# A change to a kernel

A Trainium2 kernel in raw Bass. Each change is traced through the code before it is run; then its result is given, and at the end why.

## The inputs

From the reference program:

~~~python
kernel_name = 'mk_audio_tower_d2_tok_audfeat256_r4_16f496'
~~~

The reference program's inputs, by name, type and shape:

~~~text
x: float32 [64, 375, 16]
L0_tok_W: float32 [64, 256]
L0_tok_b: float32 [64]
L0_tok_gamma: float32 [64]
L0_tok_beta: float32 [64]
L0_attn_Wq: float32 [64, 64]
L0_attn_bq: float32 [64]
L0_attn_Wk: float32 [64, 64]
L0_attn_bk: float32 [64]
L0_attn_Wv: float32 [64, 64]
L0_attn_bv: float32 [64]
L0_attn_Wl: float32 [64, 64]
L0_attn_bl: float32 [64]
L0_attn_gamma: float32 [64]
L0_attn_beta: float32 [64]
L0_ffn_router_w: float32 [32, 64]
L0_ffn_router_b: float32 [32]
L0_ffn_W1: float32 [32, 64, 16]
L0_ffn_b1: float32 [32, 16]
L0_ffn_W2: float32 [32, 16, 64]
L0_ffn_b2: float32 [32, 64]
L1_attn_kw1: float32 [64, 64]
L1_attn_kb1: float32 [64]
L1_attn_kw2: float32 [32, 64]
L1_attn_kb2: float32 [32]
L1_attn_qw1: float32 [64, 64]
L1_attn_qb1: float32 [64]
L1_attn_qw2: float32 [32, 64]
L1_attn_qb2: float32 [32]
L1_attn_vw: float32 [64, 64]
L1_attn_vb: float32 [64]
L1_ffn_sW1: float32 [64, 64]
L1_ffn_sb1: float32 [64]
L1_ffn_sW2: float32 [64, 128]
L1_ffn_sb2: float32 [128]
L1_ffn_sW3: float32 [128, 64]
L1_ffn_sb3: float32 [64]
L1_ffn_eW1: float32 [4, 64, 128]
L1_ffn_eb1: float32 [4, 128]
L1_ffn_eW2: float32 [4, 128, 64]
L1_ffn_eb2: float32 [4, 64]
L1_ffn_eW3: float32 [4, 64, 64]
L1_ffn_eb3: float32 [4, 64]
L1_ffn_gW: float32 [64, 4]
L1_ffn_gb: float32 [4]
~~~

## The kernel

This version passes the check below. Parts that the changes do not touch are left out, as marked.

~~~python
from contextlib import ExitStack
import numpy as np
import concourse.bass as bass
from concourse import mybir
B, SEQ, FEAT = 64, 375, 16
PATCH, STRIDE, D = 16, 8, 64
TOK = (SEQ - PATCH) // STRIDE + 1
BLOCKS = TOK + PATCH // STRIDE - 1
P = 128
HALVES = P // D
HB = B // HALVES
CHUNKS = 4
CB = HB // CHUNKS
CW = CB * TOK
PADW = CW + D - TOK
CJ = CB // 2
TT = 60
NT = CW // (2 * TT)
NE, NH = 32, 16
MT = NE * NH // P
KP = 32
SH1, SH2, EH1, EH2, EX = 64, 128, 128, 64, 4
BANKS = 8
BIG = 2.0 ** 100
EPS = 1e-5
PI = float(np.float32(np.pi))
F32 = mybir.dt.float32
F32R = mybir.dt.float32r
BF16 = mybir.dt.bfloat16
ALU = mybir.AluOpType
ACT = mybir.ActivationFunctionType
LN_EXP = "natural_log_exp_and_others"
AX = mybir.AxisListType
PACK = [
    ("tokW", P), ("center", P), ("tokb", 1), ("tokg", 1), ("tokbeta", 1),
    ("mean", P), ("Wq", P), ("Wk", P), ("Wv", P), ("Wl", P), ("bq", 1), ("bk", 1), ("bv", 1), ("bl", 1),
    ("bng", 1), ("bnb", 1), ("avg", P), ("ident", P),
    ("router", HALVES * NE), ("routerb", HALVES * NE), ("rank", HALVES * NE),
    ("W1", MT * P), ("M1", MT * P), ("W2", MT * D), ("B2", HALVES * P),
    ("kw1", P), ("qw1", P), ("kw2", P), ("qw2", P), ("vw", P), ("vb", CB * D), ("causal", TOK),
    ("kb1", 1), ("qb1", 1), ("kb2", 1), ("qb2", 1), ("fold", 1), ("sbias", 1),
    ("gW", HALVES * EX), ("gb", HALVES * EX), ("grank", HALVES * EX),
    ("sW1", P), ("sW2", HALVES * P), ("sW3", D), ("eW1", EX * P), ("eW2", EX * D),
    ("eW3", 2 * D), ("eB3", P), ("gsel", HALVES * 2 * P),
    ("sb1", 1), ("sb2", 1), ("sb3", 1), ("eb1", EX), ("eb2", 2),
]
COL, WIDTH = {}, dict(PACK)
_at = 0
for _n, _w in PACK:
    COL[_n] = _at
    _at += _w
PACKW = _at
CUT1 = COL["mean"]
CUT2 = COL["router"]
HID_ACT, HID_DVE = (0, 1, 3, 5, 6), (2, 4, 7)
GT_AT, GATES_IN = 3, ((), (0, 1), (2,), (3,))
E1_ACT = ((0, 1, 3, 4, 5, 7), (0, 2, 4, 6), (0, 2, 4, 6), (0, 2, 4, 6))
RELU_ACT = 2
LG_BEHIND, LG_AT = 3, 1
BN_AFTER = 1
OH_AT = 4
AHEAD = 2
def live(c):
    return 0 <= c < CHUNKS
def psum_plan():
    plan, uses, drains, release, count = {}, [0] * BANKS, [0] * BANKS, [0] * BANKS, 0
    readers = {"k": 2}
    def fill(tile, hold=8):
        nonlocal count
        b = release.index(min(release))
        after = drains[b] + readers.get(tile[0], 1)
        plan[tile] = (b, uses[b], drains[b], after)
        uses[b] += 1
        drains[b] = after
        release[b] = count + hold
        count += 1
    fill("setup", 1)
    for s in range(CHUNKS + 9):
        for tile, behind, hold in (("tok", 0, 12), ("var0", 1, 4), ("cen1", 2, 12), ("var1", 3, 4), ("q", 4, 4),
                                   ("k", 4, 5), ("s", 5, 7), ("v", 5, 5), ("pta", 7, 5), ("ptb", 7, 5),
                                   ("pv", 8, 5), ("wl", 9, 5)):
            if live(s - behind):
                fill((tile, s - behind), hold)
    for c in range(CHUNKS):
        if c == BN_AFTER:
            fill("bn1", 4)
        fill(("cen2", c), 12)
    for s in range(CHUNKS + 4):
        for tile, behind, hold in (("lg", LG_BEHIND, 7), ("var2", 1, 3)):
            if live(s - behind) and (tile, s - behind) != ("lg", CHUNKS - 1):
                fill((tile, s - behind), hold)
    for c in range(CHUNKS + 6):
        if live(c):
            for i in range(HALVES * MT):
                if c == 0 and i == 0:
                    fill(("oh", 0, 0), 4), fill(("oh", 0, 1), 4)
                fill(("hid", c, i))
                if c == 0 and i == max(LG_AT, AHEAD - 1):
                    fill(("lg", CHUNKS - 1), 7)
                if i == OH_AT and live(c + 1):
                    fill(("oh", c + 1, 0), 6), fill(("oh", c + 1, 1), 6)
        if live(c - 1):
            fill(("moe", c - 1), 6)
        if live(c - 2):
            fill(("cen3", c - 2), 16)
        if live(c - 3):
            fill(("var3", c - 3), 4)
        if live(c - 6):
            fill(("q1", c - 6), 6)
        if live(c - 5):
            fill(("k1", c - 5), 6)
        if c == 7:
            fill(("v3", 0), 5)
    for c in range(CHUNKS):
        fill(("k2", c)), fill(("q2", c))
    for c in range(1, CHUNKS):
        fill(("v3", c), 5)
    for s in range(CHUNKS + 4):
        for tile, behind, hold in (("st", 0, 4), ("ret", 1, 4), ("cen4", 2, 9), ("var4", 3, 3), ("s1", 4, 4)):
            if tile == "s1" and s == 4:
                fill("gate", 12)
            if live(s - behind):
                fill((tile, s - behind), hold)
    for c in range(CHUNKS):
        fill(("s2a", c)), fill(("s2b", c))
    for c in range(CHUNKS + 1):
        if live(c):
            for i in range(HALVES * EX):
                fill(("e1", c, i))
                if i == GT_AT:
                    for g in GATES_IN[c]:
                        fill(("gt", g), 8)
        if c:
            for i in (0, 2):
                fill(("e2", c - 1, i)), fill(("e2", c - 1, i + 1)), fill(("g", c - 1, i)), fill(("g", c - 1, i + 1))
            fill(("fin", c - 1))
    return plan
def audio_tower_kernel(nc, xblk, wpack, out):
    plan = psum_plan()
    each = range(CHUNKS)
    with ExitStack() as ctx:
        def sb(name, *free, dt=F32):
            return ctx.enter_context(nc.sbuf_tensor(name, [P, *free], dt))
        def sem(name):
            return ctx.enter_context(nc.semaphore(name))
        bank = [ctx.enter_context(nc.psum_tensor(f"bank{i}", [P, 512], F32)) for i in range(BANKS)]
        filled = [sem(f"filled{i}") for i in range(BANKS)]
        drained = [sem(f"drained{i}") for i in range(BANKS)]
        GT = CHUNKS * NT * HALVES
        W = sb("W", PACKW)
        X = sb("X", CHUNKS, HALVES, CB, BLOCKS)
        tokW = sb("tokW_centred", 2 * D + 1)
        eps = sb("eps", 1)
        sq = sb("sq", CHUNKS, CW)
        lnv = sb("lnv", CHUNKS, CW)
        rstd = sb("rstd", CHUNKS, CW)
        z = sb("z", CHUNKS, CW)
        h0 = sb("h0", CHUNKS, CW)
        x1 = sb("x1", CHUNKS, PADW)
        q = sb("q", CHUNKS, PADW)
        diag = sb("diag", CHUNKS, CB, HALVES, TOK)
        v = sb("v", CHUNKS, CJ, HALVES, D)
        mx = sb("mx", CHUNKS, CB)
        e = sb("e", CHUNKS, PADW)
        rsum = sb("rsum", CHUNKS, CB)
        rinv = sb("rinv", CHUNKS, CB)
        pT = sb("pT", CHUNKS, CB, 2, TOK)
        stats = sb("stats", CHUNKS, 6)
        bn = sb("bn", 12)
        h01 = sb("h01", CHUNKS, CW)
        x2 = sb("x2", CHUNKS, PADW)
        lmx = sb("lmx", CHUNKS, NT * HALVES)
        first = sb("first", CHUNKS, NT * HALVES, NE)
        onehot = sb("onehot", 2, NT, HALVES, 2, NE, dt=BF16)
        xs = sb("xs", 2, HALVES, CHUNKS, CW, dt=F32R)
        ident_b = sb("ident_b", P, dt=BF16)
        ident_r = sb("ident_r", P, dt=F32R)
        w1s = sb("w1s", 2, MT, P, dt=F32R)
        e1s = sb("e1s", 2, EX, P, dt=F32R)
        center_r = sb("center_r", P, dt=F32R)
        b2s = sb("b2s", HALVES, P, dt=F32R)
        b3s = sb("b3s", P, dt=F32R)
        gsel = sb("gsel", 4, P, dt=F32R)
        hid = sb("hid", 2, HALVES * MT, CW)
        gl = sb("gl", GT, EX)
        ga = sb("ga", GT, EX)
# ... lines 187 to 205 left out
        def w(name, lo=0, n=None, rows=slice(0, P)):
            n = WIDTH[name] if n is None else n
            return W[rows, COL[name] + lo:COL[name] + lo + n]
# ... lines 209 to 211 left out
        CONSTANTS = 9
# ... lines 213 to 229 left out
        def ps(tile, rows=slice(0, P), n=CW):
            return bank[plan[tile][0]][rows, 0:n]
        def claim(pe, tile):
            b, use, before, _ = plan[tile]
            if use:
                pe.wait_ge(drained[b], before)
        def full(tile):
            return filled[plan[tile][0]]
        def arrived(eng, tile):
            b, use, _, _ = plan[tile]
            eng.wait_ge(filled[b], use + 1)
        def free(tile):
            return drained[plan[tile][0]]
        def evacuated(eng, tile):
            b, _, _, after = plan[tile]
            eng.wait_ge(drained[b], after)
        def y_wait(eng, c):
            eng.wait_ge(*((y_ready, c + 1) if c < RELU_ACT else (y2_ready, c - RELU_ACT + 1)))
# ... lines 248 to 250 left out
        def _(sp):
# ... lines 252 to 256 left out
            for r in range(2):
                for c in each:
                    n = CHUNKS * r + c
                    if r:
                        arrived(sp, ("hid", c, HALVES * MT - 1))
                    for part, src, ready, count in ((0, xh, xh_ready, n + 1), (1, xl, xl_ready[c], r + 1)):
                        sp.wait_ge(ready, count)
# ... lines 264 to 273 left out
        def _(pe):
            mm = nc.tensor.matmul
            def centre(i, src, c):
                t = (f"cen{i}", c)
                claim(pe, t)
                mm(ps(t), w("center"), src[:, c, 0:CW], start=True, stop=True).then_inc(full(t), 1)
            def centre_parts(i, c):
                t = (f"cen{i}", c)
                pe.wait_ge(weights_split, SPLITS)
                pe.wait_ge(hlo_ready, c + 1)
                claim(pe, t)
                mm(ps(t), center_r[:, :], hh[:, c, :], start=True, stop=False)
                mm(ps(t), center_r[:, :], hlo[:, c, :], start=False, stop=True).then_inc(full(t), 1)
            def variance(i, c):
                pe.wait_ge(sq_ready[i], c + 1)
                t = (f"var{i}", c)
                claim(pe, t)
                mm(ps(t), w("mean"), sq[:, c, :], start=True, stop=True).then_inc(full(t), 1)
            def values(t, x, weight):
                claim(pe, t)
                c = t[1]
                for b in range(CB):
                    j, s = b // 2, b % 2
                    last = mm(bank[plan[t][0]][half[s], j * P:j * P + P], x[:, c, b * TOK:b * TOK + D],
                              w(weight), start=True, stop=True)
                last.then_inc(full(t), 1)
            def products(t, stationary, diagonal):
                claim(pe, t)
                c = t[1]
                for b in range(CB):
                    j, s = b // 2, b % 2
                    last = mm(bank[plan[t][0]][half[s], 2 * j * TOK:2 * (j + 1) * TOK],
                              stationary[:, c, b * TOK:b * TOK + D], diagonal[:, c, b, :, :], start=True, stop=True)
                last.then_inc(full(t), 1)
            def weighted_values(t, pairs):
                claim(pe, t)
                c = t[1]
                for j in range(CJ):
                    for h in range(HALVES):
                        last = mm(bank[plan[t][0]][half[h], 2 * j * TOK:2 * (j + 1) * TOK],
                                  v[:, c, j, h, :], pairs[:, c, HALVES * j + h, :, :], start=True, stop=True)
                last.then_inc(full(t), 1)
# ... lines 316 to 379 left out
            def router_logits(c):
                t = ("lg", c)
                pe.wait_ge(w_loaded[2], 16)
                evacuated(pe, ("cen2", c))
                claim(pe, t)
                for i in range(2 * NT):
                    u, r = i // 2, i % 2
                    last = mm(bank[plan[t][0]][half[r], u * HALVES * NE:(u + 1) * HALVES * NE],
                              x2[:, c, i * TT:i * TT + D], w("router"), start=True, stop=True)
                last.then_inc(full(t), 1)
            for s in range(CHUNKS + 4):
                if live(s):
                    y_wait(pe, s)
                    mm(ps(("cen2", s)), w("center"), hl[:, s, 0:CW], start=False, stop=True).then_inc(full(("cen2", s)), 1)
                if 0 <= s - LG_BEHIND < CHUNKS - 1:
                    router_logits(s - LG_BEHIND)
                if live(s - 1):
                    variance(2, s - 1)
            def one_hot_rows(c):
                pe.wait_ge(oh_ready, c + 1)
                for h in range(HALVES):
                    t = ("oh", c, h)
                    claim(pe, t)
                    for u in range(NT):
                        last = mm(bank[plan[t][0]][half[1], 2 * u * TT:2 * (u + 1) * TT],
                                  onehot[:, c % 2, u, h].rearrange("p i e -> p (i e)"),
                                  ident_b[:, :].rearrange("p (s t) -> p s t", s=2)[:, :, 0:TT], start=True, stop=True)
                    last.then_inc(full(t), 1)
            def hidden(c, i):
                t = ("hid", c, i)
                claim(pe, t)
                mm(ps(t), w1s[:, 0, i % MT, :], xs[:, 0, i // MT, c, :], start=True, stop=False)
            def hidden_own(c, i):
                t = ("hid", c, i)
                mm(ps(t), w1s[:, 1, i % MT, :], xs[:, 1, i // MT, c, :], start=False, stop=True).then_inc(full(t), 1)
            for c in range(CHUNKS + 6):
                if live(c):
# ... lines 417 to 422 left out
                    for h in range(HALVES):
                        evacuated(pe, ("oh", c, h))
                    for i in range(HALVES * MT):
                        if i >= AHEAD:
                            hidden(c, i)
                        hidden_own(c, i)
                        if c == 0 and i == LG_AT:
                            router_logits(CHUNKS - 1)
                        if i == OH_AT and live(c + 1):
                            one_hot_rows(c + 1)
                if live(c - 1):
                    t = ("moe", c - 1)
                    claim(pe, t)
                    for h in range(HALVES):
                        mm(ps(t), b2s[:, h, :], xs[:, 1, h, c - 1, :], start=(h == 0), stop=False)
                    for m in range(MT):
                        for h in range(HALVES):
                            evacuated(pe, ("hid", c - 1, h * MT + m))
                            last = mm(ps(t, half[h]), w("W2", m * D, D), hid[:, (c - 1) % 2, h * MT + m, :],
                               start=False, stop=(m == MT - 1))
                    last.then_inc(full(t), 1)
                if live(c - 2):
# ... lines 445 to 516 left out
                                              ident_r[:, :].rearrange("p (s t) -> p s t", s=2)[:, :, 0:TT],
                                              start=True, stop=True)
                                last.then_inc(full(t), 1)
                if c:
                    evacuated(pe, ("gt", c - 1))
                    for h in range(HALVES):
                        for pair in range(2):
                            i = 2 * h + pair
                            t = ("e2", c - 1, i)
                            claim(pe, t)
                            for j in range(2):
                                x = 2 * pair + j
                                evacuated(pe, ("e1", c - 1, h * EX + x))
                                last = mm(ps(t, half[j]), w("eW2", x * D, D), hid[:, (c - 1) % 2, h * EX + x, :],
                                          start=True, stop=True)
                            last.then_inc(full(t), 1)
                        for pair in range(2):
                            i = 2 * h + pair
                            t = ("g", c - 1, i)
                            claim(pe, t)
                            mm(ps(t), gsel[:, i, :], gT[:, c - 1, :], start=True, stop=True).then_inc(full(t), 1)
                    t = ("fin", c - 1)
                    claim(pe, t)
                    mm(ps(t), b3s[:, :], gT[:, c - 1, :], start=True, stop=False)
                    for h, n in enumerate(("s2a", "s2b")):
                        evacuated(pe, (n, c - 1))
                        mm(ps(t, half[h]), w("sW3"), s2[h][:, c - 1, :], start=False, stop=False)
                    for pair in range(2):
                        for h in range(HALVES):
                            evacuated(pe, ("g", c - 1, 2 * h + pair))
                            last = mm(ps(t, half[h]), w("eW3", pair * D, D), ge[:, (c - 1) % 2, 2 * h + pair, :],
                                      start=False, stop=(pair == 1))
                    last.then_inc(full(t), 1)
        @block.scalar
        def _(act):
            f = nc.scalar.activation
            def square(i, tile, c, bias=0.0):
                arrived(act, (tile, c))
                f(sq[:, c, :], ps((tile, c)), ACT.Square, bias=bias).then_inc(sq_ready[i], 1)
            def log_variance(i, c):
                t = (f"var{i}", c)
                arrived(act, t)
                f(lnv[:, c, :], ps(t), ACT.Ln, bias=eps[:, 0:1]).then_inc(free(t), 1)
            def deviation(i, c):
                evacuated(act, (f"var{i}", c))
                f(rstd[:, c, :], lnv[:, c, :], ACT.Exp, scale=-0.5).then_inc(rstd_ready[i], 1)
            def split_hi(x, tile, c):
                evacuated(act, (tile, c))
                f(xh[:, c, :], x[:, c, 0:CW], ACT.Copy).then_inc(xh_ready, 1)
            act.dma_start(X[:, 0], xblk[:, 0]).then_inc(x_loaded[0], 16)
            act.preload_act_table_set(LN_EXP)
            act.wait_ge(constants, 1)
            evacuated(act, "setup")
            for s in range(CHUNKS + 9):
                if live(s):
                    square(0, "tok", s, tokW[:, 2 * D:2 * D + 1])
                if live(s - 1):
                    log_variance(0, s - 1)
                if live(s - 1):
                    deviation(0, s - 1)
                if live(s - 2):
                    square(1, "cen1", s - 2)
                if live(s - 3):
                    log_variance(1, s - 3)
                if live(s - 3):
                    deviation(1, s - 3)
                if live(s - 4):
                    c = s - 4
                    act.wait_ge(w_loaded[1], 16)
                    arrived(act, ("q", c))
                    f(q[:, c, 0:CW], ps(("q", c)), ACT.Identity, bias=w("bq")).then_inc(free(("q", c)), 1)
                    act.wait_ge(constants, CONSTANTS)
                    arrived(act, ("k", c))
                    f(diag[half[1], c, :, 1, :], ps(("k", c), half[1]).rearrange("p (b t) -> p b t", t=TOK),
                      ACT.Identity, bias=w("bk", rows=half[1])).then_inc(free(("k", c)), 1)
                if live(s - 5):
                    c = s - 5
                    evacuated(act, ("s", c))
                    f(e[:, c, 0:CW], e[:, c, 0:CW], ACT.Exp, scale=1.0 / D).then_inc(e_ready, 1)
                    arrived(act, ("v", c))
                    f(v[:, c].rearrange("p j h d -> p (j h d)"), ps(("v", c), n=CB * D), ACT.Copy)\
                        .then_inc(free(("v", c)), 1)
                if live(s - 7):
                    c = s - 7
                    arrived(act, ("pta", c))
                    for r in range(2):
                        rows = slice(D * r, D * r + TOK)
                        last = f(pT[rows, c, 0:4, r, :],
                                 bank[plan[("pta", c)][0]][rows, :].rearrange("p (g s n) -> p g s n", s=2, n=D)[:, :, r, 0:TOK],
                                 ACT.Copy)
                    last.then_inc(free(("pta", c)), 1)
                if live(s - 9):
                    c = s - 9
                    act.wait_ge(stats_ready, c + 1)
                    f(hl[:, c, 0:CW], ps(("wl", c)), ACT.Identity, bias=w("bl")).then_inc(free(("wl", c)), 1)
            act.wait_ge(bn_step, 4)
            f(bn[:, 5:6], bank[plan["bn1"][0]][:, 1:2], ACT.Ln, bias=bn[:, 4:5]).then_inc(free("bn1"), 1)
            evacuated(act, "bn1")
            f(bn[:, 6:7], bn[:, 5:6], ACT.Exp, scale=-0.5).then_inc(bn_rstd, 1)
            act.wait_ge(bn_step, 6)
            for c in range(RELU_ACT):
                f(hl[:, c, 0:CW], hl[:, c, 0:CW], ACT.Relu, bias=bn[:, 8:9], scale=bn[:, 7:8]).then_inc(y_ready, 1)
            def route_rows(c):
                for h in range(HALVES):
                    t = ("oh", c, h)
                    arrived(act, t)
                    f(xs[half[1], 1, h, c, :], ps(t, half[1]), ACT.Copy).then_inc(free(t), 1)
            for s in range(CHUNKS + 2):
                if live(s):
                    square(2, "cen2", s)
                if live(s - 1):
                    log_variance(2, s - 1)
                if s == CHUNKS + 1:
                    route_rows(0)
                if live(s - 2):
                    split_hi(x2, "cen2", s - 2)
                if live(s - 1):
                    deviation(2, s - 1)
            for c in range(CHUNKS + 4):
                if 0 <= c - 2 < CHUNKS - 1:
                    evacuated(act, ("moe", c - 2))
                    f(hh[:, c - 2, :], h2[:, c - 2, :], ACT.Copy).then_inc(hh_ready, 1)
                if live(c):
                    if c >= 2:
                        arrived(act, ("moe", c - 2))
                    for i in HID_ACT:
                        t = ("hid", c, i)
                        arrived(act, t)
                        f(hid[:, c % 2, i, :], ps(t), ACT.Relu).then_inc(free(t), 1)
                        if i == OH_AT - 1 and live(c + 1):
                            route_rows(c + 1)
                if live(c - 2):
                    square(3, "cen3", c - 2)
                if live(c - 3):
                    log_variance(3, c - 3)
                    deviation(3, c - 3)
            act.preload_act_table(ACT.Tanh)
            for c in each:
                for n, dst in (("k1", k1), ("q1", q1)):
                    arrived(act, (n, c))
                    f(dst[:, c, 0:CW], ps((n, c)), ACT.Tanh, bias=w(n[0] + "b1")).then_inc(free((n, c)), 1)
            for c in each:
                for n, dst in (("k2", kf), ("q2", qf)):
                    arrived(act, (n, c))
                    f(dst[:, c, 0:CW], ps((n, c)), ACT.Tanh, bias=w(n[0] + "b2")).then_inc(free((n, c)), 1)
            act.preload_act_table(ACT.Sin)
            for c in each:
                act.wait_ge(k_folded, c + 1)
                f(kf[:, c, 0:CW], kf[:, c, 0:CW], ACT.Sin, bias=w("sbias"), scale=PI).then_inc(kf_ready, 1)
                act.wait_ge(q_folded, c + 1)
                for h in range(HALVES):
                    last = f(diag[half[h], c, :, h, :], qf[half[h], c, 0:CW].rearrange("p (b t) -> p b t", t=TOK),
                             ACT.Sin, bias=w("sbias", rows=half[h]), scale=PI)
                last.then_inc(qf_ready, 1)
            act.preload_act_table_set(LN_EXP)
            for s in range(2, CHUNKS + 4):
                if live(s - 2):
                    square(4, "cen4", s - 2)
                if live(s - 3):
                    log_variance(4, s - 3)
                    deviation(4, s - 3)
                if live(s - 4):
                    c = s - 4
                    split_hi(x4, "cen4", c)
                    arrived(act, ("s1", c))
                    f(s1[:, c, :], ps(("s1", c)), ACT.Relu, bias=w("sb1")).then_inc(free(("s1", c)), 1)
            act.wait_ge(gate_step, 2)
            f(ga[:, :, :], gl[:, :, :], ACT.Exp).then_inc(gate_exp, 1)
            for c in each:
                for h, n in enumerate(("s2a", "s2b")):
                    arrived(act, (n, c))
                    f(s2[h][:, c, :], ps((n, c)), ACT.Relu, bias=w("sb2")).then_inc(free((n, c)), 1)
            act.wait_ge(gate_step, 17)
            f(gs[:, 5, :], gs[:, 4, :], ACT.Exp).then_inc(gate_exp, 1)
            for c in range(CHUNKS + 1):
                if c < CHUNKS:
                    if c >= 2:
                        arrived(act, ("e2", c - 2, 3))
                    for i in E1_ACT[c]:
                        t = ("e1", c, i)
                        arrived(act, t)
                        f(hid[:, c % 2, i, :], ps(t), ACT.Relu, bias=w("eb1", i % EX, 1)).then_inc(free(t), 1)
                        if i == 4 and c == 1:
                            t = ("gt", 0)
                            arrived(act, t)
                            f(gT[:, 0, :], ps(t), ACT.Copy).then_inc(free(t), 1)
                if c:
                    for i in range(4):
                        t = ("e2", c - 1, i)
                        arrived(act, t)
                        if c >= 3:
                            evacuated(act, ("g", c - 3, i))
                        f(e2[:, (c - 1) % 2, i, :], ps(t), ACT.Relu, bias=w("eb2", i % 2, 1)).then_inc(free(t), 1)
        @block.gpsimd
        def _(pool):
            pool.memset(eps[:, :], EPS).then_inc(constants, 1)
            for t in (x1, q, e, x2):
                pool.memset(t[:, :, CW:PADW], 0.0).then_inc(constants, 1)
            pool.memset(twice[:, :, :, :, TOK:D].rearrange("p c g i m -> p (c g i) m"), 0.0).then_inc(constants, 1)
            for t in (diag, pT):
                pool.memset(t[:, :, :, :, :], 0.0).then_inc(constants, 1)
            pool.memset(gp[:, :, :, :].bitcast(F32), 0.0).then_inc(constants, 1)
            for c in each:
                pool.wait_ge(h0_ready, c + 1)
                evacuated(pool, ("cen1", c))
                pool.tensor_tensor(h01[:, c, :], h0[:, c, :], x1[:, c, 0:CW], ALU.add).then_inc(h01_ready, 1)
            for c in each:
                pool.wait_ge(inv_ready, c + 1)
                pool.tensor_tensor(twice[:, c, :, 1, 0:TOK], e[:, c, 0:CW].rearrange("p (g m) -> p g m", m=TOK),
                                   rinv[:, c, :].rearrange("p (g o) -> p g o", o=1).broadcast_to([P, CB, TOK]),
                                   ALU.mult).then_inc(p_ready[1], 1)
            pool.wait_ge(w_loaded[1], 16)
            pool.tensor_copy(ident_b[:, :], w("ident")).then_inc(weights_split, 1)
            pool.wait_ge(w_loaded[2], 16)
            n = 1
            def split_lo(x, c, count):
                pool.wait_ge(xh_ready, count)
                pool.tensor_tensor(xl[:, c, :], x[:, c, 0:CW], xh[:, c, :], ALU.subtract).then_inc(xl_ready[c], 1)
            for name, dst in (("W1", w1s[:, 0].rearrange("p m k -> p (m k)")),
                              ("M1", w1s[:, 1].rearrange("p m k -> p (m k)")),
                              ("B2", b2s[:, :, :].rearrange("p h m -> p (h m)")),
                              ("ident", ident_r), ("center", center_r), ("gsel", gsel), ("eW1", e1s), ("eB3", b3s[:, :])):
                if name == "ident":
                    assert n == SPLITS1
                    for c in each:
                        split_lo(x2, c, c + 1)
                src = w(name)
                if name in ("ident", "center", "gsel"):
                    flat = dst[:, :] if name != "gsel" else dst[:, :, :].rearrange("p i m -> p (i m)")
                    pool.tensor_copy(flat, src).then_inc(weights_split, 1)
                    n += 1
                elif name in ("W1", "M1", "B2", "eB3"):
                    pool.tensor_copy(dst, src).then_inc(weights_split, 1)
                    n += 1
                    for rows in {"W1": (), "M1": (half[0], slice(D + NE, P)), "B2": (slice(D + NE, P),), "eB3": (half[1],)}[name]:
                        pool.wait_ge(weights_split, n)
                        pool.tensor_tensor(dst[rows], w(name, rows=rows), dst[rows], ALU.subtract)\
                            .then_inc(weights_split, 1)
                        n += 1
                else:
                    hi, lo = (dst[:, i].rearrange("p x m -> p (x m)") for i in range(2))
                    pool.tensor_copy(hi, src).then_inc(weights_split, 1)
                    n += 1
                    pool.wait_ge(weights_split, n)
                    pool.tensor_tensor(lo, src, hi, ALU.subtract).then_inc(weights_split, 1)
                    n += 1
                pool.wait_ge(weights_split, n)
            assert n == SPLITS
            for c in range(CHUNKS - 1):
                pool.wait_ge(hh_ready, c + 1)
                pool.tensor_tensor(hlo[:, c, :], h2[:, c, :], hh[:, c, :], ALU.subtract).then_inc(hlo_ready, 1)
# ... lines 768 to 770 left out
        def _(dve):
            tt, ts, stt = nc.vector.tensor_tensor, nc.vector.tensor_scalar, nc.vector.scalar_tensor_tensor
            def across(column, n):
                return column.rearrange("p (g o) -> p g o", o=1).broadcast_to([column.shape[0], column.shape[1], n])
            def normalise(i, dst, c):
                dve.wait_ge(rstd_ready[i], c + 1)
                t = (f"cen{i}", c)
                tt(dst[:, c, 0:CW], ps(t), rstd[:, c, :], ALU.mult).then_inc(free(t), 1)
# ... lines 779 to 794 left out
                    dve.wait_ge(w_loaded[1], 16)
                    dve.wait_ge(constants, CONSTANTS)
                    arrived(dve, ("k", c))
                    ts(diag[half[0], c, :, 0, :], ps(("k", c), half[0]).rearrange("p (b t) -> p b t", t=TOK),
                       w("bk", rows=half[0]), None, ALU.add).then_inc(free(("k", c)), 1)
                if live(s - 5):
                    c = s - 5
                    arrived(dve, ("s", c))
                    scores = ps(("s", c)).rearrange("p (b m) -> p b m", b=CB)
                    nc.vector.reduce_max(mx[:, c, :], scores, AX.X).then_inc(max_ready, 1)
                    dve.wait_ge(max_ready, c + 1)
                    tt(e[:, c, 0:CW].rearrange("p (b m) -> p b m", b=CB), scores, across(mx[:, c, :], TOK),
                       ALU.subtract).then_inc(free(("s", c)), 1)
                if live(s - 6):
                    c = s - 6
                    ec = e[:, c, 0:CW].rearrange("p (b m) -> p b m", b=CB)
                    dve.wait_ge(e_ready, c + 1)
                    nc.vector.reduce_sum(rsum[:, c, :], ec, AX.X).then_inc(sum_ready, 1)
                    dve.wait_ge(sum_ready, c + 1)
                    nc.vector.reciprocal(rinv[:, c, :], rsum[:, c, :]).then_inc(inv_ready, 1)
                    dve.wait_ge(inv_ready, c + 1)
                    tt(twice[:, c, :, 0, 0:TOK], ec, across(rinv[:, c, :], TOK), ALU.mult).then_inc(p_ready[0], 1)
                if live(s - 7):
                    c = s - 7
                    arrived(dve, ("ptb", c))
                    for r in range(2):
                        rows = slice(D * r, D * r + TOK)
                        last = nc.vector.tensor_copy(
                            pT[rows, c, 4:8, r, :],
                            bank[plan[("ptb", c)][0]][rows, :].rearrange("p (g s n) -> p g s n", s=2, n=D)[:, :, r, 0:TOK])
                    last.then_inc(free(("ptb", c)), 1)
                if live(s - 8):
                    c = s - 8
                    arrived(dve, ("pv", c))
                    ts(at[:, c, :], ps(("pv", c)), w("bv"), None, ALU.add).then_inc(free(("pv", c)), 1)
                if live(s - 9):
                    c = s - 9
                    arrived(dve, ("wl", c))
                    nc.vector.bn_stats(stats[:, c, :], ps(("wl", c))).then_inc(stats_ready, 1)
            dve.wait_ge(stats_ready, CHUNKS)
            nc.vector.bn_aggr(bn[:, 0:2], stats[:, :, :]).then_inc(bn_step, 1)
            arrived(dve, "bn1")
            mean = bank[plan["bn1"][0]][:, 0:1]
            tt(bn[:, 3:4], bn[:, 0:1], mean, ALU.subtract).then_inc(bn_step, 1)
            stt(out=bn[:, 2:3], in0=mean, scalar=-1.0, in1=w("bl"), op0=ALU.mult, op1=ALU.subtract).then_inc(bn_step, 1)
            dve.wait_ge(bn_step, 2)
            stt(out=bn[:, 4:5], in0=bn[:, 3:4], scalar=bn[:, 3:4], in1=eps[:, 0:1], op0=ALU.mult, op1=ALU.add)\
                .then_inc(bn_step, 1)
            dve.wait_ge(bn_rstd, 1)
            tt(bn[:, 7:8], bn[:, 6:7], w("bng"), ALU.mult).then_inc(bn_step, 1)
            dve.wait_ge(bn_step, 5)
            stt(out=bn[:, 8:9], in0=bn[:, 2:3], scalar=bn[:, 7:8], in1=w("bnb"), op0=ALU.mult, op1=ALU.add)\
                .then_inc(bn_step, 1)
            dve.wait_ge(bn_step, 6)
            for c in range(RELU_ACT, CHUNKS):
                evacuated(dve, ("wl", c))
                ts(hl[:, c, 0:CW], hl[:, c, 0:CW], bn[:, 7:8], bn[:, 8:9], ALU.mult, ALU.add).then_inc(y_step, 1)
            for c in range(RELU_ACT, CHUNKS):
                dve.wait_ge(y_step, c - RELU_ACT + 1)
                ts(hl[:, c, 0:CW], hl[:, c, 0:CW], 0.0, None, ALU.max).then_inc(y2_ready, 1)
            for c in each:
                y_wait(dve, c)
                dve.wait_ge(h01_ready, c + 1)
                tt(h1[:, c, :], h01[:, c, :], hl[:, c, 0:CW], ALU.add).then_inc(h1_ready, 1)
            def logits(c):
                t = ("lg", c)
                arrived(dve, t)
                tt(lg[:, c].rearrange("p (u h) e -> p u (h e)", u=NT),
                   ps(t, n=NT * HALVES * NE).rearrange("p (u g) -> p u g", u=NT),
                   w("routerb").rearrange("p (o g) -> p o g", o=1).broadcast_to([P, NT, HALVES * NE]),
                   ALU.add).then_inc(free(t), 1)
            def largest(c):
                evacuated(dve, ("lg", c))
                nc.vector.reduce_max(lmx[:, c, :], lg[:, c], AX.X).then_inc(route_step[c], 1)
            def mark(c):
                dve.wait_ge(route_step[c], 1)
                tt(first[:, c], lg[:, c], across(lmx[:, c, :], NE), ALU.is_equal).then_inc(route_step[c], 1)
            def rank_marks(c):
                dve.wait_ge(route_step[c], 2)
                by_tile = first[:, c].rearrange("p (u h) e -> p u (h e)", u=NT)
                tt(by_tile, by_tile, w("rank").rearrange("p (o g) -> p o g", o=1).broadcast_to([P, NT, HALVES * NE]),
                   ALU.mult).then_inc(route_step[c], 1)
            def first_rank(c):
                dve.wait_ge(route_step[c], 3)
                nc.vector.reduce_max(lmx[:, c, :], first[:, c], AX.X).then_inc(route_step[c], 1)
            def one_hot(c):
                dve.wait_ge(route_step[c], 4)
                if c >= 2:
                    arrived(dve, ("oh", c - 2, 1))
                groups = NT * HALVES
                tt(onehot[:, c % 2].rearrange("p u h i e -> p (u h) i e"),
                   first[:, c].rearrange("p g (i e) -> p g i e", i=1).broadcast_to([P, groups, 2, NE]),
                   lmx[:, c, :].rearrange("p (g i e) -> p g i e", i=1, e=1).broadcast_to([P, groups, 2, NE]),
                   ALU.is_equal).then_inc(oh_ready, 1)
            normalise(2, x2, 0)
            logits(0)
            largest(0)
            normalise(2, x2, 1)
            mark(0)
            rank_marks(0)
            first_rank(0)
            normalise(2, x2, 2)
            one_hot(0)
            logits(1)
            largest(1)
            normalise(2, x2, 3)
            mark(1)
            logits(2)
            rank_marks(1)
            largest(2)
            first_rank(1)
            logits(3)
            one_hot(1)
            mark(2)
            largest(3)
            rank_marks(2)
            mark(3)
            first_rank(2)
            rank_marks(3)
            one_hot(2)
            first_rank(3)
            for c in range(CHUNKS + 4):
                if live(c):
                    if c >= 2:
                        arrived(dve, ("moe", c - 2))
                    for i in HID_DVE:
                        t = ("hid", c, i)
                        arrived(dve, t)
                        ts(hid[:, c % 2, i, :], ps(t), 0.0, None, ALU.max).then_inc(free(t), 1)
                    if c == 0:
                        one_hot(3)
                if live(c - 1):
                    t = ("moe", c - 1)
                    arrived(dve, t)
                    stt(out=h2[:, c - 1, :], in0=ps(t), scalar=0.0, in1=h1[:, c - 1, :],
                        op0=ALU.max, op1=ALU.add).then_inc(free(t), 1)
                if live(c - 3):
                    normalise(3, x3, c - 3)
            def layer1_values(c):
                t = ("v3", c)
                arrived(dve, t)
                tt(v[:, c].rearrange("p j h d -> p (j h d)"), ps(t, n=CB * D), w("vb"), ALU.add).then_inc(free(t), 1)
            layer1_values(0)
            for c in each:
                for n, folded, dst in (("k2", k_folded, kf), ("q2", q_folded, qf)):
                    evacuated(dve, (n, c))
                    stt(out=dst[:, c, 0:CW], in0=dst[:, c, 0:CW], scalar=w("fold"), in1=dst[:, c, 0:CW],
                        op0=ALU.mult, op1=ALU.min).then_inc(folded, 1)
            for c in range(1, CHUNKS):
                layer1_values(c)
            for s in range(CHUNKS + 4):
                if live(s):
                    t = ("st", s)
                    arrived(dve, t)
                    for r in range(2):
                        rows = slice(D * r, D * r + TOK)
                        last = tt(pT[rows, s, :, r, :], ps(t, rows).rearrange("p (g n) -> p g n", n=TOK),
                                  w("causal", rows=rows).rearrange("p (o n) -> p o n", o=1).broadcast_to([TOK, CB, TOK]),
                                  ALU.mult)
                    last.then_inc(free(t), 1)
                if live(s - 1):
                    t = ("ret", s - 1)
                    arrived(dve, t)
                    tt(h3[:, s - 1, :], ps(t), h2[:, s - 1, :], ALU.add).then_inc(free(t), 1)
                if live(s - 3):
                    normalise(4, x4, s - 3)
            arrived(dve, "gate")
            G = slice(0, P)
            tt(gl[G].rearrange("p (t h) e -> p t (h e)", h=HALVES),
               ps("gate", G, GT * EX).rearrange("p (t g) -> p t g", g=HALVES * EX),
               w("gb", rows=G).rearrange("p (o g) -> p o g", o=1).broadcast_to([P, GT // HALVES, HALVES * EX]),
               ALU.add).then_inc(free("gate"), 1)
            evacuated(dve, "gate")
            rank = w("grank", 0, EX, G).rearrange("p (o e) -> p o e", o=1).broadcast_to([P, GT, EX])
            nc.vector.reduce_max(gs[G, 0, :], gl[G], AX.X).then_inc(gate_step, 1)
            dve.wait_ge(gate_step, 1)
            tt(gl[G], gl[G], across(gs[G, 0, :], EX), ALU.subtract).then_inc(gate_step, 1)
            dve.wait_ge(gate_exp, 1)
            nc.vector.reduce_sum(gs[G, 1, :], ga[G], AX.X).then_inc(gate_step, 1)
            dve.wait_ge(gate_step, 3)
            nc.vector.reciprocal(gs[G, 2, :], gs[G, 1, :]).then_inc(gate_step, 1)
            dve.wait_ge(gate_step, 4)
            tt(ga[G], ga[G], across(gs[G, 2, :], EX), ALU.mult).then_inc(gate_step, 1)
            dve.wait_ge(gate_step, 5)
            nc.vector.reduce_max(gs[G, 0, :], ga[G], AX.X).then_inc(gate_step, 1)
            dve.wait_ge(gate_step, 6)
            tt(gc[G], ga[G], across(gs[G, 0, :], EX), ALU.is_equal).then_inc(gate_step, 1)
            dve.wait_ge(gate_step, 7)
            tt(gc[G], gc[G], rank, ALU.mult).then_inc(gate_step, 1)
            dve.wait_ge(gate_step, 8)
            nc.vector.reduce_max(gs[G, 3, :], gc[G], AX.X).then_inc(gate_step, 1)
            dve.wait_ge(gate_step, 9)
            tt(gm1[G], gc[G], across(gs[G, 3, :], EX), ALU.is_equal).then_inc(gate_step, 1)
            dve.wait_ge(gate_step, 10)
            stt(out=gl[G], in0=gm1[G], scalar=-2.0, in1=ga[G], op0=ALU.mult, op1=ALU.add).then_inc(gate_step, 1)
            dve.wait_ge(gate_step, 11)
            nc.vector.reduce_max(gs[G, 1, :], gl[G], AX.X).then_inc(gate_step, 1)
            dve.wait_ge(gate_step, 12)
            tt(gc[G], gl[G], across(gs[G, 1, :], EX), ALU.is_equal).then_inc(gate_step, 1)
            dve.wait_ge(gate_step, 13)
            tt(gc[G], gc[G], rank, ALU.mult).then_inc(gate_step, 1)
            dve.wait_ge(gate_step, 14)
            nc.vector.reduce_max(gs[G, 3, :], gc[G], AX.X).then_inc(gate_step, 1)
            dve.wait_ge(gate_step, 15)
            tt(gm2[G], gc[G], across(gs[G, 3, :], EX), ALU.is_equal).then_inc(gate_step, 1)
            tt(gs[G, 4, :], gs[G, 1, :], gs[G, 0, :], ALU.subtract).then_inc(gate_step, 1)
            dve.wait_ge(gate_exp, 2)
            ts(gs[G, 6, :], gs[G, 5, :], 1.0, None, ALU.add).then_inc(gate_step, 1)
            dve.wait_ge(gate_step, 18)
            nc.vector.reciprocal(gs[G, 2, :], gs[G, 6, :]).then_inc(gate_step, 1)
            dve.wait_ge(gate_step, 19)
            tt(gs[G, 7, :], gs[G, 5, :], gs[G, 2, :], ALU.mult).then_inc(gate_step, 1)
            tt(gm1[G], gm1[G], across(gs[G, 2, :], EX), ALU.mult).then_inc(gate_step, 1)
            dve.wait_ge(gate_step, 20)
            tt(gm2[G], gm2[G], across(gs[G, 7, :], EX), ALU.mult).then_inc(gate_step, 1)
            dve.wait_ge(gate_step, 22)
            tt(gsum[G], gm1[G], gm2[G], ALU.add).then_inc(gate_step, 1)
            dve.wait_ge(gate_step, 23)
            gates = gsum[:, :, :].rearrange("p (t h) e -> p t (h e)", h=HALVES)
            parts = gp[:, :, :, :].rearrange("p c u (r k g) -> p (c u) r k g", r=2, g=HALVES * EX)
            hi, lo = parts[:, :, :, 0, :], parts[:, :, :, 1, :]
            gates = gates.rearrange("p t (r g) -> p t r g", r=1).broadcast_to([P, CHUNKS * NT, 2, HALVES * EX])
            nc.vector.tensor_copy(hi, gates).then_inc(gate_step, 1)
            dve.wait_ge(gate_step, 24)
            tt(lo, gates, hi, ALU.subtract).then_inc(gp_ready, 1)
            for c in range(CHUNKS + 1):
                if c < CHUNKS:
                    if c >= 2:
                        arrived(dve, ("e2", c - 2, 3))
                    for i in range(HALVES * EX):
                        if i not in E1_ACT[c]:
                            t = ("e1", c, i)
                            arrived(dve, t)
                            ts(hid[:, c % 2, i, :], ps(t), w("eb1", i % EX, 1), 0.0, ALU.add, ALU.max)\
                                .then_inc(free(t), 1)
                        if i == 5 and c:
                            t = ("gt", c)
                            arrived(dve, t)
                            nc.vector.tensor_copy(gT[:, c, :], ps(t)).then_inc(free(t), 1)
                if c:
                    for i in range(4):
                        t = ("g", c - 1, i)
                        arrived(dve, t)
                        evacuated(dve, ("e2", c - 1, i))
                        tt(ge[:, (c - 1) % 2, i, :], ps(t), e2[:, (c - 1) % 2, i, :], ALU.mult).then_inc(free(t), 1)
                    t = ("fin", c - 1)
                    arrived(dve, t)
                    stt(out=res[:, c - 1, :], in0=ps(t), scalar=w("sb3"), in1=h3[:, c - 1, :],
                        op0=ALU.add, op1=ALU.add).then_inc(free(t), 1)
def pack_weights(a):
    pack = np.zeros((P, PACKW), np.float32)
    def put(name, block, row=0, lo=0):
        pack[row:row + block.shape[0], COL[name] + lo:COL[name] + lo + block.shape[1]] = block
    def both(name, block):
        for h in range(HALVES):
            put(name, block, D * h, block.shape[1] * h)
    def column(name, vec, lo=0):
        for r in range(0, P, len(vec)):
            put(name, vec[:, None], r, lo)
# ... lines 1054 to 1067 left out
    pack[:, COL["avg"]:COL["avg"] + P] = np.tile(np.float32(0.5) * eye, (2, 2))
    put("ident", np.eye(P, dtype=np.float32))
    both("router", a["L0_ffn_router_w"].T)
    put("routerb", np.tile(a["L0_ffn_router_b"], (P, HALVES)))
    put("rank", np.tile(np.arange(NE, 0, -1, dtype=np.float32), (P, HALVES)))
# ... lines 1073 to 1081 left out
    for r in (D, D + NE):
        put("M1", own.reshape(NE, NE * NH), r)
    for m in range(MT):
        put("W2", w2[m * P:m * P + P], 0, m * D)
    for n in "kq":
        both(n + "w1", a[f"L1_attn_{n}w1"].T)
        both(n + "w2", np.tile(a[f"L1_attn_{n}w2"].T, (1, 2)))
# ... lines 1089 to 1091 left out
    put("vb", np.tile(a["L1_attn_vb"], (P, CB)))
# ... lines 1093 to 1098 left out
    put("gb", np.tile(a["L1_ffn_gb"], (P, HALVES)))
    put("grank", np.tile(np.arange(EX, 0, -1, dtype=np.float32), (P, HALVES)))
# ... lines 1101 to 1120 left out
def kernel(**inputs):
# ... lines 1122 to 1127 left out
    args = [nc.dram_tensor(n, v.shape, F32, kind="ExternalInput").ap() for n, v in arrays.items()]
    out = nc.dram_tensor("out", (P, CHUNKS, CW), F32, kind="ExternalOutput").ap()
# ... lines 1130 to 1134 left out
~~~

## The check

Each version is built for the chip and then run in the instruction-level simulator with its race detector on. The run must end, and the outputs must be finite and agree with the reference within bounds. A version can fail by a data race, a semaphore race, a deadlock, NaN or inf, wrong values, a read of memory that it has not written, or a refusal by the build. The simulator fills memory that was never written with NaN and refuses most reads of bytes that still belong to an earlier tile.

## Change 1, to the kernel above

~~~diff
--- before.py
+++ after.py
@@ -56,9 +56,9 @@
 GT_AT, GATES_IN = 3, ((), (0, 1), (2,), (3,))
 E1_ACT = ((0, 1, 3, 4, 5, 7), (0, 2, 4, 6), (0, 2, 4, 6), (0, 2, 4, 6))
 RELU_ACT = 2
-LG_BEHIND, LG_AT = 3, 1
+LG_BEHIND, LG_AT = 3, 2
 BN_AFTER = 1
-OH_AT = 4
+OH_AT = 5
 AHEAD = 2
 def live(c):
     return 0 <= c < CHUNKS
~~~

### Trace

1. The diff, hunk by hunk.
- `LG_AT` 1→2: read by the plan as `i == max(LG_AT, AHEAD - 1)` and by the PE loop as `i == LG_AT`. It moves the fill and the issue of ("lg", 3), and so its bank and its `filled`/`drained` counts.
- `OH_AT` 4→5: read in three places. These are the plan (`i == OH_AT`), the PE loop (`one_hot_rows(c + 1)`), and the scalar loop (`if i == OH_AT - 1 and live(c + 1)`, which calls `route_rows(c + 1)`). It touches the banks of ("oh", 1..3, 0/1) and `xs[half[1], 1, h, c, :]`.

2. `LG_AT`, plan order against PE order. For c=0 the plan now fills oh(0,0), oh(0,1), hid 0, 1, 2, then lg(3), since max(2, 1) = 2. The printed PE loop at i=2 issues `hidden(0, 2)` because 2 >= AHEAD, then `hidden_own(0, 2)`, then `router_logits(3)`. The start of hid 0 and 1 falls in the partly omitted lines 417-422. With that prefetch the order is hid 0, 1, 2, lg(3), which agrees with the plan.

3. Could lg(3) now wait for something VectorE drains only after `logits(3)`? VectorE reads hid(0,2) after `logits(3)`, since 2 is in `HID_DVE`. `fill` takes the bank with the smallest `release`, and hid(0,2) has just been given `count + 8`, so lg(3) does not land on that bank. hid 0 and 1 are drained by ScalarE. `hidden_own(0, 2)` itself writes a bank already claimed. The lg(0..2) tiles are drained by `logits(0..2)`, which precede `logits(3)` on VectorE. No cycle shows here.

4. `OH_AT`, plan against PE. In both, oh(c+1, 0/1) follows hid(c, 5) and precedes hid(c, 6). On the PE, i=5 runs `hidden(c, 5)`, `hidden_own(c, 5)`, `one_hot_rows(c + 1)`; the plan fills hid 5, then the two oh tiles. These agree for c = 0, 1, 2, and `live(4)` is false for c = 3.

5. `OH_AT`, the scalar loop. Is the drain still reached? The loop is `for i in HID_ACT:` with `HID_ACT = (0, 1, 3, 5, 6)`. The test was i == 3, which is a member. It is now i == 4, and 4 is in `HID_DVE = (2, 4, 7)`. For c=0, i takes 0, 1, 3, 5, 6 and none equals 4; c=1 and c=2 go the same way. So `route_rows(1)`, `route_rows(2)` and `route_rows(3)` are never emitted. The only other call is `route_rows(0)` at `s == CHUNKS + 1`.

6. What depends on the missing call? `route_rows` holds the only printed `.then_inc(free(t), 1)` for oh tiles, and it writes `xs[half[1], 1, h, c, :]`. At c=1 the PE runs `evacuated(pe, ("oh", c, h))`, that is `wait_ge(drained[b], after)` with `after` one above the drains planned before oh(1,0). That increment is not issued.

7. Could another increment on that bank's `drained` make up the count? A later tile on the same bank must pass `claim`, which waits for `drained[b] >= before`, where `before` already includes the oh drain. A prefetched hid(1,0) or hid(1,1) on such a bank would block even earlier. Draining by a later tile therefore cannot happen, and the PE stops for ever.

8. The other engines at that point. `hidden_own(1, 0)` carries the `filled` increment for hid(1,0) and sits behind the wait, so ScalarE stops at `arrived` for hid(1,0) in its c=1 trip. VectorE finishes its c=0 hid tiles and `one_hot(3)`, then stops at hid(1,2). Nothing downstream frees the PE.

9. Does a bad read come first? The unwritten half of `xs[:, 1, h, 1, :]` is read by `hidden_own(1, i)` and by moe(1), both after the stuck wait. `hidden` reads `xs[:, 0, ...]` only. No unwritten read precedes the stop. Before it, oh(1,h) is filled under `oh_ready >= 2`, signalled by `one_hot(1)`, which VectorE issues before its hid loop, so that part proceeds.

10. Forecast: the certain fault is the dropped `route_rows(1)`, because `OH_AT - 1` = 4 is not in `HID_ACT`. It leaves the PE waiting on `drained` for oh(1,0) on every schedule. The lg move is consistent, and the missing xs rows are never reached. The version should hang.

Verdict before the run: it deadlocks (chance of passing: 2 in 100).

### Result

The version deadlocked.

~~~text
DeadlockException: Deadlock detected!
simulate(): machine quiescent with 22 timeline(s) still parked — deadlock:
  core 0 I-1440: parked on SemWait { wait: SyncWait { sync_type: semaphore, id: 103, ant_name: Some("filled3"), wait_mode: sem_ge_imm, wait_value: Some(10), wait_reg: None }, receive_overhead_ns: 8 }
  core 0 I-1765: parked on SemWait { wait: SyncWait { sync_type: semaphore, id: 174, ant_name: Some("hh_ready"), wait_mode: sem_ge_imm, wait_value: Some(1), wait_reg: None }, receive_overhead_ns: 35 }
[cut]
~~~

## Trying a fix

Step 5 found it. The `hh_ready` >= 1 line is GpSimd's first `hlo` wait, whose signal comes only in ScalarE's c=2 trip; step 8 stops ScalarE in c=1. The `filled3` >= 10 line is some `arrived` wait, its owner unnamed. The message is cut before any `drained` line.

~~~diff
--- before.py
+++ after.py
@@ -644,5 +644,5 @@
                         arrived(act, t)
                         f(hid[:, c % 2, i, :], ps(t), ACT.Relu).then_inc(free(t), 1)
-                        if i == OH_AT - 1 and live(c + 1):
+                        if i == max(j for j in HID_ACT if j <= OH_AT) and live(c + 1):
                             route_rows(c + 1)
                 if live(c - 2):
~~~

The new test selects 5 for `OH_AT` = 5, so each `route_rows(c + 1)` is emitted once, after ScalarE drains hid(c, 5) and before hid(c, 6). That is the order in which PE and plan fill those tiles, and no drain count changes. For the old value 4 it selects 3, as before. The remaining risk is the moved lg(3) and the changed banks around left-out lines 417 to 422, which the deadlock hid; trace step 3 finds no cycle there. Chance of passing: 90 in 100.

The patched version passed the check.

The run ends and the values agree; the patched version was not run on a chip. The patch cures the fault: `route_rows(c + 1)` is emitted again, and both moved constants stay. It adds no wait beyond those inside the restored `route_rows` calls. What it gives up is `OH_AT - 1`: ScalarE drains hid(c, 5) before the oh tiles. The lg move was not run alone. The literal `i == 4 and c == 1` leans on `E1_ACT[1]` likewise.

## Why change 1 failed

The deciding rule comes from the code: a wait needs its increment to be emitted, and a call placed by comparing a loop index with a constant is emitted only if the loop visits that value. Before the change the pair 4 and 3 protected these lines, since 3 is in `HID_ACT`.

A chip would likely hang too (not run): the Trainium skill names unsatisfiable semaphore waits as a usual cause of hangs.

The trace in hindsight. The forecast of a deadlock was right. Step 5 decided it, and steps 6 to 8 hold. Step 2 rested on the omitted prefetch lines, and step 3 argued the bank choice without computing the whole plan. The patched version keeps `LG_AT` at 2 and `OH_AT` at 5 and passes, so the lg move and the new bank order, as combined there, cause no failure in the simulator. No second fault appeared.

To carry over. When a constant is compared with a loop index to trigger a call, check that the value compared (here `OH_AT - 1`, not `OH_AT`) is in the list this engine actually iterates, for every trip, and which semaphore increments disappear if it is not.
